# First version of the gated cross-attention and mixture-of-experts block, with five hand-synchronised engine streams and per-engine loops

A Trainium2 kernel in raw Bass, reviewed for correctness before it was run.

## The reference

~~~python
import numpy as np
import jax
import jax.numpy as jnp
def _softmax(x, axis=-1):
    return jax.nn.softmax(x, axis=axis)
def _gelu(x):
    return jax.nn.gelu(x, approximate=True)
def _silu(x):
    return jax.nn.silu(x)
def _sigmoid(x):
    return jax.nn.sigmoid(x)
def _layernorm(x, axis=-1, eps=1e-05):
    m = jnp.mean(x, axis=axis, keepdims=True)
    v = jnp.var(x, axis=axis, keepdims=True)
    return (x - m) / jnp.sqrt(v + eps)
def _scatter_add(tgt, idx, src, axis=0):
    return tgt.at[idx].add(src)
def _segment_sum(src, seg, n):
    return jax.ops.segment_sum(src, seg, n)
kernel_name = 'mk_flamingo_gated_d1_seqx_r8_c08aa6'
def setup_inputs(seed: int=0):
    np.random.seed(seed)
    _w = jnp.asarray
    def _rec_inputs():
        import jax
        import jax.numpy as jnp
        _rk = jax.random.key(seed)
        x = -0.000125 + 0.9999 * jax.random.normal(jax.random.fold_in(_rk, 1), (128, 64, 128), jnp.float32)
        _lenS = 64 - jax.random.randint(jax.random.fold_in(_rk, 7), (128,), 0, max(1, 64 // 4) + 1, jnp.int32)
        _lenS2 = 64 - jax.random.randint(jax.random.fold_in(_rk, 8), (128,), 0, max(1, 64 // 4) + 1, jnp.int32)
        _ctx_1024P = jax.random.normal(jax.random.fold_in(_rk, 11), (128, 16, 128), jnp.float32)
        _ctx_1024c = jax.random.dirichlet(jax.random.fold_in(_rk, 511), 0.3 * jnp.ones((16,), jnp.float32), (128, 64))
        _ctx_1024t = jnp.einsum('bsk,bkd->bsd', _ctx_1024c, _ctx_1024P)
        _ctx_1024t = _ctx_1024t * jax.lax.rsqrt(jnp.mean(jnp.square(_ctx_1024t)) + 1e-12) * 0.953939
        ctx_1024 = -1.52775e-05 + 0.999936 * (_ctx_1024t + 0.3 * jax.random.normal(jax.random.fold_in(_rk, 611), (128, 64, 128), jnp.float32))
        _g = jax.random.normal(jax.random.fold_in(_rk, 9001), (2, 1), jnp.float32)
        _g = jnp.sign(_g) * jnp.maximum(jnp.abs(_g), 1.0) + (_g == 0) * 1.0
        g_xattn = _g[0]
        g_ffn = _g[1]
        return (x, ctx_1024, g_xattn, g_ffn)
    x, ctx_1024, g_xattn, g_ffn = _rec_inputs()
    def _L0_xattn_setup():
        import jax, jax.numpy as jnp
        import numpy as np
        import math
        NHEADS = 16
        CAUSAL = True
        NEG_INF = -1e+18
        key = jax.random.key(seed)
        kq, kk, kv = jax.random.split(key, 3)
        B, S, D = (4, 1024, 128)
        q = jax.random.normal(kq, (B, S, D), dtype=jnp.float32)
        k = jax.random.normal(kk, (B, S, D), dtype=jnp.float32)
        v = jax.random.normal(kv, (B, S, D), dtype=jnp.float32)
        return {'q': q, 'k': k, 'v': v}
    _L0_xattn_all = _L0_xattn_setup()
    _L0_xattn_in = {k: v for k, v in _L0_xattn_all.items() if k in ()}
    del _L0_xattn_all
    def _L0_ffn_setup():
        import jax, jax.numpy as jnp
        import numpy as np
        D, H, E, K, S = (128, 256, 8, 2, 1)
        B, L = (4, 256)
        key = jax.random.key(seed)
        ks = jax.random.split(key, 9)
        std = 0.02
        return {'x': jax.random.normal(ks[0], (B, L, D), dtype=jnp.float32), 'router_w': jax.random.normal(ks[1], (E, D), dtype=jnp.float32) * std, 'experts_bias': jnp.zeros((E,), dtype=jnp.float32), 'w1': jax.random.normal(ks[2], (E, D, H), dtype=jnp.float32) * std, 'w3': jax.random.normal(ks[3], (E, D, H), dtype=jnp.float32) * std, 'w2': jax.random.normal(ks[4], (E, H, D), dtype=jnp.float32) * std, 'sw1': jax.random.normal(ks[5], (S, D, H), dtype=jnp.float32) * std, 'sw3': jax.random.normal(ks[6], (S, D, H), dtype=jnp.float32) * std, 'sw2': jax.random.normal(ks[7], (S, H, D), dtype=jnp.float32) * std}
    _L0_ffn_all = _L0_ffn_setup()
    _L0_ffn_in = {k: v for k, v in _L0_ffn_all.items() if k in ('router_w', 'experts_bias', 'w1', 'w3', 'w2', 'sw1', 'sw3', 'sw2')}
    del _L0_ffn_all
    return {'x': x, 'ctx_1024': ctx_1024, 'g_xattn': g_xattn, 'g_ffn': g_ffn, 'L0_ffn_router_w': _L0_ffn_in['router_w'], 'L0_ffn_experts_bias': _L0_ffn_in['experts_bias'], 'L0_ffn_w1': _L0_ffn_in['w1'], 'L0_ffn_w3': _L0_ffn_in['w3'], 'L0_ffn_w2': _L0_ffn_in['w2'], 'L0_ffn_sw1': _L0_ffn_in['sw1'], 'L0_ffn_sw3': _L0_ffn_in['sw3'], 'L0_ffn_sw2': _L0_ffn_in['sw2']}
def reference(x, ctx_1024, g_xattn, g_ffn, L0_ffn_router_w, L0_ffn_experts_bias, L0_ffn_w1, L0_ffn_w3, L0_ffn_w2, L0_ffn_sw1, L0_ffn_sw3, L0_ffn_sw2):
    import jax
    import jax.numpy as jnp
    def _L0_xattn_ref(q, k, v):
        import jax, jax.numpy as jnp
        import numpy as np
        import math
        NHEADS = 16
        CAUSAL = True
        NEG_INF = -1e+18
        B, S, D = q.shape
        hd = D // NHEADS
        qh = q.reshape(B, S, NHEADS, hd)
        kh = k.reshape(B, S, NHEADS, hd)
        vh = v.reshape(B, S, NHEADS, hd)
        scores = jnp.einsum('bsqd,bskd->bsqk', qh, kh) / math.sqrt(hd)
        if CAUSAL:
            mask = jnp.tril(jnp.ones((NHEADS, NHEADS), dtype=bool))
            scores = jnp.where(mask, scores, jnp.asarray(NEG_INF, scores.dtype))
        attn = jax.nn.softmax(scores, axis=-1)
        out = jnp.einsum('bsqk,bskd->bsqd', attn, vh)
        return out.reshape(B, S, D)
    def _L0_ffn_ref(x, router_w, experts_bias, w1, w3, w2, sw1, sw3, sw2):
        import jax, jax.numpy as jnp
        import numpy as np
        D, H, E, K, S = (128, 256, 8, 2, 1)
        B, L = (4, 256)
        b, l, d = x.shape
        xf = x.reshape(-1, d)
        sg = jnp.einsum('td,sdh->tsh', xf, sw1)
        su = jnp.einsum('td,sdh->tsh', xf, sw3)
        shared_out = jnp.einsum('tsh,shd->td', jax.nn.silu(sg) * su, sw2)
        logits = xf @ router_w.T + experts_bias
        rw, sel = jax.lax.top_k(logits, K)
        rw = jax.nn.softmax(rw.astype(jnp.float32), axis=-1).astype(x.dtype)
        cw = (jax.nn.one_hot(sel, E, dtype=x.dtype) * rw[..., None]).sum(axis=1)
        g = jnp.einsum('td,edh->teh', xf, w1)
        u = jnp.einsum('td,edh->teh', xf, w3)
        eo = jax.nn.silu(g) * u
        moe_out = jnp.einsum('te,teh,ehd->td', cw, eo, w2)
        return (moe_out + shared_out).reshape(b, l, d)
    x = x + jnp.tanh(g_xattn[0]) * _L0_xattn_ref(_layernorm(x, axis=-1), ctx_1024, ctx_1024)
    x = x + jnp.tanh(g_ffn[0]) * _L0_ffn_ref(_layernorm(x, axis=-1), L0_ffn_router_w, L0_ffn_experts_bias, L0_ffn_w1, L0_ffn_w3, L0_ffn_w2, L0_ffn_sw1, L0_ffn_sw3, L0_ffn_sw2)
    return x
_drawn_inputs = setup_inputs
def setup_inputs(seed=0):
    import zlib
    import numpy as np
    out = dict(_drawn_inputs(seed))
    spreads = {'L0_ffn_experts_bias': (0.0, 0.8)}
    factors = {'L0_ffn_router_w': 8.0,
     'L0_ffn_w1': 8.0,
     'L0_ffn_w3': 8.0,
     'L0_ffn_w2': 8.0,
     'L0_ffn_sw1': 8.0,
     'L0_ffn_sw3': 8.0,
     'L0_ffn_sw2': 8.0}
    for name, (base, spread) in spreads.items():
        noise = np.random.default_rng([zlib.crc32(name.encode()), seed]).standard_normal(out[name].shape)
        drawn = base * np.exp(spread * noise) if base else spread * noise
        out[name] = jnp.asarray(drawn.astype(out[name].dtype))
    for name, factor in factors.items():
        out[name] = (out[name] * factor).astype(out[name].dtype)
    return out
~~~

## The kernel

A first version; none has passed the check yet.

The kernel processes 512 tokens per macro step, four per partition, in a loop of two steps per trip with double-buffered input and output. Attention across the 16 heads of a token is laid out by diagonals: GpSimd forms the q·k products, Vector reduces them and forms the weighted values, and TensorE sums the diagonals in PSUM through an identity matmul. A second layer norm feeds a top-2 router and nine experts, the ninth being the shared expert with weight 1. Each handoff between engines, and each dependent pair on one engine other than TensorE, is ordered by a counting semaphore.

~~~python
import concourse.bass as bass
from concourse import mybir
from contextlib import ExitStack
def gated_attention_moe(nc, x, ctx_in, g_xattn, g_ffn, router_w, experts_bias, w1, w3, w2, sw1, sw3, sw2, out):
    fp32 = mybir.dt.float32
    ALU = mybir.AluOpType
    ACT = mybir.ActivationFunctionType
    X = mybir.AxisListType.X
    P = 128
    B, S, D = x.shape
    TOKENS = B * S
    NH = 16
    HD = D // NH
    E, _, H = w1.shape
    NE = E + 1
    HC = H // P
    T = 4
    MACROS = TOKENS // (P * T)
    SCALE = float(HD) ** -0.5
    EPS = 1e-5
    NEG = -1e30
    WIDTH = [(NH - g) * HD for g in range(NH)]
    START = [T * sum(WIDTH[:g]) for g in range(NH)]
    PAIRS = T * sum(WIDTH)
    BLK = P * T * D
    x_f = x.rearrange("b s d -> (b s d)")
    x_v = x.rearrange("b s d -> (b s) d").rearrange("(m p t) d -> p m t d", p=P, t=T)
    c_v = ctx_in.rearrange("b s d -> (b s) d").rearrange("(m p t) d -> p m t d", p=P, t=T)
    o_v = out.rearrange("b s d -> (b s) d").rearrange("(m p t) d -> p m t d", p=P, t=T)
    stack = ExitStack()
    with stack:
        def sb(name, shape, dt=fp32):
            return stack.enter_context(nc.sbuf_tensor(name, shape, dt))
        def pb(name, shape):
            return stack.enter_context(nc.psum_tensor(name, shape, fp32))
        def sem(name):
            return stack.enter_context(nc.semaphore(name))
        w13 = sb("w13", [P, NE, 2 * H])
        w2s = sb("w2s", [P, NE, HC, D])
        rw = sb("rw", [E, D])
        rwT = sb("rwT", [P, E])
        bias = sb("bias", [P, E])
        rev = sb("rev", [P, E])
        ident = sb("ident", [P, P])
        mhalf = sb("mhalf", [P, T])
        eps = sb("eps", [P, T])
        pause = sb("pause", [P, 1])
        gate = sb("gate", [P, 2])
        tg = sb("tg", [P, 2])
        xt = sb("xt", [P, 2, T, D])
        ct = sb("ct", [P, 2, T, D])
        stats = sb("stats", [P, T, 6])
        mv = sb("mv", [P, T, 2])
        ve = sb("ve", [P, T])
        rstd = sb("rstd", [P, T])
        xn = sb("xn", [P, T, D])
        prod = sb("prod", [P, PAIRS])
        pv = sb("pv", [P, PAIRS])
        sc = sb("sc", [P, T, NH, NH])
        ex = sb("ex", [P, T, NH, NH])
        mx = sb("mx", [P, T, NH])
        sm = sb("sm", [P, T, NH])
        rs = sb("rs", [P, T, NH])
        att = sb("att", [P, T, D])
        x1 = sb("x1", [P, T, D])
        xnT = sb("xnT", [P, T, P])
        lg = sb("lg", [P, T, E])
        eq = sb("eq", [P, T, E])
        key = sb("key", [P, T, E])
        oh = sb("oh", [P, 2, T, E])
        lg2 = sb("lg2", [P, T, E])
        m12 = sb("m12", [P, 2, T])
        kk = sb("kk", [P, 2, T])
        dd = sb("dd", [P, 4, T])
        cw = sb("cw", [P, T, NE])
        cw_b = sb("cw_b", [P, T, E])
        sil = sb("sil", [P, H])
        eo = sb("eo", [P, 2, H])
        eoT = sb("eoT", [P, HC, P])
        acc = sb("acc", [P, T, D])
        res = sb("res", [P, 2, T, D])
        ps_o = pb("ps_o", [P, T * D])
        ps_x = pb("ps_x", [P, T * P])
        ps_l = pb("ps_l", [P, T, E])
        ps_g = [pb(f"ps_g{n}", [P, 2 * H]) for n in range(2)]
        ps_e = pb("ps_e", [P, HC * P])
        ps_y = pb("ps_y", [P, D])
        names = ("small pause rwt rwtc w cst ident0 ident gates tanh in0 in1 stats mv ve rstd xn qk score mx sub exp sum rs pv o att x1 "
                 "xnt xntc logit v d dexp cw gu sil eo et etc y acc res out0 out1").split()
        s = {n: sem("s_" + n) for n in names}
        s_in = [s["in0"], s["in1"]]
        s_out = [s["out0"], s["out1"]]
        def heads(ap):
            return ap.rearrange("p t (q d) -> p t q d", d=HD)
        def diag(buf, g):
            return buf[:, START[g]:START[g] + T * WIDTH[g]]
        block = stack.enter_context(nc.Block())
        @block.sync
        def _(sp):
            def load(at, h):
                for src, dst in ((x, xt), (ctx_in, ct)):
                    flat = src.rearrange("b s d -> (b s d)")
                    sp.dma_start(dst[:, h], flat[bass.ds(at, BLK)].rearrange("(p t d) -> p t d", p=P, t=T)).then_inc(s_in[h], 16)
            load(0, 0)
            load(BLK, 1)
            sp.dma_start(rw[:], router_w).then_inc(s["small"], 16)
            sp.dma_start(bias[:], experts_bias.partition_broadcast(P)).then_inc(s["small"], 16)
            sp.dma_start(w13[:, 0:E, 0:H], w1.rearrange("e d h -> d e h")).then_inc(s["w"], 16)
            sp.dma_start(w13[:, 0:E, H:2 * H], w3.rearrange("e d h -> d e h")).then_inc(s["w"], 16)
            sp.dma_start(w13[:, E, 0:H], sw1[0]).then_inc(s["w"], 16)
            sp.dma_start(w13[:, E, H:2 * H], sw3[0]).then_inc(s["w"], 16)
            for e in range(E):
                sp.dma_start(w2s[:, e], w2[e].rearrange("(c p) d -> p c d", p=P)).then_inc(s["w"], 16)
            sp.dma_start(w2s[:, E], sw2[0].rearrange("(c p) d -> p c d", p=P)).then_inc(s["w"], 16)
            with sp.Fori(0, MACROS // 2 - 1) as i:
                for h in range(2):
                    m = sp.snap(2 * i + h)
                    x1_made = sp.snap(2 * i + h + 1)
                    pv_made = sp.snap(NH * (2 * i + h) + NH)
                    res_made = sp.snap(T * (2 * i + h) + T)
                    nxt = sp.snap((2 * i + h + 2) * (P * T * D))
                    now = sp.snap((2 * i + h) * (P * T * D))
                    sp.wait_ge(s["x1"], x1_made)
                    sp.wait_ge(s["pv"], pv_made)
                    load(nxt, h)
                    sp.wait_ge(s["res"], res_made)
                    sp.dma_start(out.rearrange("b s d -> (b s d)")[bass.ds(now, BLK)].rearrange("(p t d) -> p t d", p=P, t=T), res[:, h]).then_inc(s_out[h], 16)
            for m in (MACROS - 2, MACROS - 1):
                sp.wait_ge(s["res"], T * (m + 1))
                sp.dma_start(o_v[:, m], res[:, m % 2]).then_inc(s_out[m % 2], 16)
            sp.wait_ge(s_out[0], 8 * MACROS)
            sp.wait_ge(s_out[1], 8 * MACROS)
        @block.gpsimd
        def _(pool):
            nc.gpsimd.memset(ident[:], 0.0).then_inc(s["ident0"], 1)
            nc.gpsimd.memset(mhalf[:], -0.5).then_inc(s["cst"], 1)
            nc.gpsimd.memset(eps[:], EPS).then_inc(s["cst"], 1)
            pool.wait_ge(s["ident0"], 1)
            nc.gpsimd.affine_select(out=ident[:], in_=ident[:], compare_op=ALU.not_equal, fill=1.0, base=0,
                                    pattern=[[-1, P]], channel_multiplier=1).then_inc(s["ident"], 1)
            def inv_std(n):
                pool.wait_ge(s["mv"], T * (n + 1))
                nc.gpsimd.tensor_tensor(ve[:], mv[:, :, 1], eps[:], ALU.add).then_inc(s["ve"], 1)
                pool.wait_ge(s["ve"], n + 1)
                nc.gpsimd.tensor_tensor(rstd[:], ve[:], mhalf[:], ALU.pow).then_inc(s["rstd"], 1)
            pool.wait_ge(s["cst"], 2)
            with pool.Fori(0, MACROS // 2) as i:
                for h in range(2):
                    m = 2 * i + h
                    inv_std(2 * m)
                    pool.wait_ge(s["xn"], T * (2 * m + 1))
                    pool.wait_ge(s["score"], NH * m)
                    for g in range(NH):
                        nc.gpsimd.tensor_tensor(diag(prod, g).rearrange("p (t w) -> p t w", t=T), xn[:, :, g * HD:],
                                                ct[:, h, :, 0:WIDTH[g]], ALU.mult).then_inc(s["qk"], 1)
                    inv_std(2 * m + 1)
        @block.vector
        def _(dve):
            v = s["v"]
            nc.vector.memset(sc[:], NEG).then_inc(v, 1)
            for e in range(E):
                nc.vector.memset(rev[:, e:e + 1], float(E - e)).then_inc(v, 1)
            nc.vector.memset(cw[:, :, E:NE], 1.0).then_inc(v, 1)
            V0 = E + 2
            dve.wait_ge(v, V0)
            dve.wait_ge(s["tanh"], 1)
            dve.wait_ge(s["small"], 32)
            def norm(src, n):
                for t in range(T):
                    nc.vector.bn_stats(stats[:, t, :], src[:, t, :]).then_inc(s["stats"], 1)
                dve.wait_ge(s["stats"], T * (n + 1))
                dve.wait_ge(s["rstd"], n)
                nc.vector.memset(pause[:], 0.0).then_inc(s["pause"], 1)
                for t in range(T):
                    nc.vector.bn_aggr(mv[:, t, :], stats[:, t, :]).then_inc(s["mv"], 1)
                dve.wait_ge(s["rstd"], n + 1)
                for t in range(T):
                    nc.vector.tensor_scalar(xn[:, t, :], src[:, t, :], mv[:, t, 0:1], rstd[:, t:t + 1],
                                            ALU.subtract, ALU.mult).then_inc(s["xn"], 1)
                dve.wait_ge(s["xn"], T * (n + 1))
            with dve.Fori(0, MACROS // 2) as i:
                for h in range(2):
                    m = 2 * i + h
                    xh, vh = xt[:, h], ct[:, h]
                    dve.wait_ge(s_in[h], 32 * (i + 1))
                    norm(xh, 2 * m)
                    dve.wait_ge(s["pv"], NH * m)
                    for g in range(NH):
                        dve.wait_ge(s["qk"], NH * m + g + 1)
                        nc.vector.tensor_reduce(sc[:, :, g:NH, g], diag(prod, g).rearrange("p (t q d) -> p t q d", t=T, d=HD),
                                                X, ALU.add).then_inc(s["score"], 1)
                    dve.wait_ge(s["score"], NH * (m + 1))
                    nc.vector.reduce_max(mx[:], sc[:], X).then_inc(s["mx"], 1)
                    dve.wait_ge(s["mx"], m + 1)
                    nc.vector.tensor_tensor(ex[:], sc[:], mx[:].unsqueeze(3).broadcast_to([P, T, NH, NH]),
                                            ALU.subtract).then_inc(s["sub"], 1)
                    dve.wait_ge(s["exp"], m + 1)
                    nc.vector.reduce_sum(sm[:], ex[:], X).then_inc(s["sum"], 1)
                    for g in range(NH):
                        dve.wait_ge(s["o"], m)
                        nc.vector.tensor_tensor(
                            diag(pv, g).rearrange("p (t q d) -> p t q d", t=T, d=HD), heads(vh)[:, :, 0:NH - g, :],
                            ex[:, :, g:NH, g].unsqueeze(3).broadcast_to([P, T, NH - g, HD]), ALU.mult).then_inc(s["pv"], 1)
                    dve.wait_ge(s["sum"], m + 1)
                    nc.vector.reciprocal(rs[:], sm[:]).then_inc(s["rs"], 1)
                    dve.wait_ge(s["rs"], m + 1)
                    dve.wait_ge(s["o"], m + 1)
                    nc.vector.tensor_tensor(heads(att[:]), heads(ps_o[:].rearrange("p (t c) -> p t c", t=T)),
                                            rs[:].unsqueeze(3).broadcast_to([P, T, NH, HD]), ALU.mult).then_inc(s["att"], 1)
                    dve.wait_ge(s["att"], m + 1)
                    nc.vector.scalar_tensor_tensor(x1[:], att[:], tg[:, 0:1], xh, ALU.mult, ALU.add).then_inc(s["x1"], 1)
                    dve.wait_ge(s["x1"], m + 1)
                    norm(x1[:], 2 * m + 1)
                    LINKS = 15
                    base = V0 + LINKS * m
                    done = [0]
                    def link(ins):
                        done[0] += 1
                        ins.then_inc(v, 1)
                        dve.wait_ge(v, base + done[0])
                    def over_e(ap):
                        return ap.unsqueeze(2).broadcast_to([P, T, E])
                    dve.wait_ge(s["logit"], T * (m + 1))
                    link(nc.vector.tensor_tensor(lg[:], ps_l[:], bias[:].unsqueeze(1).broadcast_to([P, T, E]), ALU.add))
                    for k, src in enumerate((lg, lg2)):
                        if k == 1:
                            link(nc.vector.scalar_tensor_tensor(lg2[:], oh[:, 0], NEG, lg[:], ALU.mult, ALU.add))
                        link(nc.vector.reduce_max(m12[:, k], src[:], X))
                        link(nc.vector.tensor_tensor(eq[:], src[:], over_e(m12[:, k]), ALU.is_equal))
                        link(nc.vector.tensor_tensor(key[:], eq[:], rev[:].unsqueeze(1).broadcast_to([P, T, E]), ALU.mult))
                        link(nc.vector.reduce_max(kk[:, k], key[:], X))
                        link(nc.vector.tensor_tensor(oh[:, k], key[:], over_e(kk[:, k]), ALU.is_equal))
                    nc.vector.tensor_tensor(dd[:, 0], m12[:, 1], m12[:, 0], ALU.subtract).then_inc(s["d"], 1)
                    dve.wait_ge(s["dexp"], m + 1)
                    link(nc.vector.tensor_scalar(dd[:, 2], dd[:, 1], 1.0, None, ALU.add))
                    link(nc.vector.reciprocal(dd[:, 3], dd[:, 2]))
                    nc.vector.tensor_tensor(dd[:, 2], dd[:, 3], dd[:, 1], ALU.mult).then_inc(s["cw"], 1)
                    dve.wait_ge(s["cw"], 3 * m + 1)
                    nc.vector.tensor_tensor(cw[:, :, 0:E], oh[:, 0], over_e(dd[:, 3]), ALU.mult).then_inc(s["cw"], 1)
                    link(nc.vector.tensor_tensor(cw_b[:], oh[:, 1], over_e(dd[:, 2]), ALU.mult))
                    dve.wait_ge(s["cw"], 3 * m + 2)
                    nc.vector.tensor_tensor(cw[:, :, 0:E], cw[:, :, 0:E], cw_b[:], ALU.add).then_inc(s["cw"], 1)
                    dve.wait_ge(s["cw"], 3 * m + 3)
                    assert done[0] == LINKS
                    for t in range(T):
                        for k in range(NE):
                            n = NE * T * m + NE * t + k
                            dve.wait_ge(s["sil"], n + 1)
                            if t * NE + k >= 2:
                                dve.wait_ge(s["et"], n - 1)
                            nc.vector.tensor_tensor(eo[:, (t * NE + k) % 2], sil[:], ps_g[(t * NE + k) % 2][:, H:], ALU.mult)\
                                .then_inc(s["eo"], 1)
                            dve.wait_ge(s["y"], n + 1)
                            if k:
                                dve.wait_ge(s["acc"], n)
                            base_in = acc[:, t] if k else None
                            if k == 0:
                                nc.vector.tensor_scalar(acc[:, t], ps_y[:], cw[:, t, 0:1], None, ALU.mult).then_inc(s["acc"], 1)
                            else:
                                nc.vector.scalar_tensor_tensor(acc[:, t], ps_y[:], cw[:, t, k:k + 1], base_in, ALU.mult, ALU.add)\
                                    .then_inc(s["acc"], 1)
                        dve.wait_ge(s["acc"], NE * T * m + NE * (t + 1))
                        if t == 0:
                            dve.wait_ge(s_out[h], 16 * i)
                        nc.vector.scalar_tensor_tensor(res[:, h, t], acc[:, t], tg[:, 1:2], x1[:, t], ALU.mult, ALU.add)\
                            .then_inc(s["res"], 1)
                    dve.wait_ge(s["res"], T * (m + 1))
        @block.scalar
        def _(act):
            act.dma_start(gate[:, 0:1], g_xattn.partition_broadcast(P)).then_inc(s["gates"], 16)
            act.dma_start(gate[:, 1:2], g_ffn.partition_broadcast(P)).then_inc(s["gates"], 16)
            act.wait_ge(s["gates"], 32)
            nc.scalar.activation(tg[:], gate[:], ACT.Tanh).then_inc(s["tanh"], 1)
            act.wait_ge(s["rwt"], 1)
            nc.scalar.copy(rwT[:], ps_y[:, 0:E]).then_inc(s["rwtc"], 1)
            with act.Fori(0, MACROS // 2) as i:
                for h in range(2):
                    m = 2 * i + h
                    act.wait_ge(s["sub"], m + 1)
                    nc.scalar.activation(ex[:], ex[:], ACT.Exp, scale=SCALE).then_inc(s["exp"], 1)
                    act.wait_ge(s["xnt"], T * (m + 1))
                    nc.scalar.copy(xnT[:].rearrange("p t c -> p (t c)"), ps_x[:]).then_inc(s["xntc"], 1)
                    act.wait_ge(s["d"], m + 1)
                    nc.scalar.activation(dd[:, 1], dd[:, 0], ACT.Exp).then_inc(s["dexp"], 1)
                    for k in range(NE * T):
                        n = NE * T * m + k
                        act.wait_ge(s["gu"], n + 1)
                        act.wait_ge(s["eo"], n)
                        nc.scalar.activation(sil[:], ps_g[k % 2][:, 0:H], ACT.Silu).then_inc(s["sil"], 1)
                        act.wait_ge(s["et"], n + 1)
                        act.wait_ge(s["y"], n)
                        nc.scalar.copy(eoT[:].rearrange("p c k -> p (c k)"), ps_e[:]).then_inc(s["etc"], 1)
        @block.tensor
        def _(pe):
            pe.wait_ge(s["ident"], 1)
            pe.wait_ge(s["small"], 32)
            pe.wait_ge(s["w"], 16 * (4 + NE))
            nc.tensor.transpose(ps_y[:, 0:E], rw[:], ident[0:E, 0:E]).then_inc(s["rwt"], 1)
            pe.wait_ge(s["rwtc"], 1)
            with pe.Fori(0, MACROS // 2) as i:
                for h in range(2):
                    m = 2 * i + h
                    pe.wait_ge(s["att"], m)
                    for g in range(NH):
                        pe.wait_ge(s["pv"], NH * m + g + 1)
                        last = nc.tensor.matmul(ps_o[:].rearrange("p (t c) -> p t c", t=T)[:, :, g * HD:],
                                                ident[:], diag(pv, g).rearrange("p (t w) -> p t w", t=T),
                                                start=(g == 0), stop=(g == NH - 1))
                    last.then_inc(s["o"], 1)
                    pe.wait_ge(s["xn"], T * (2 * m + 2))
                    pe.wait_ge(s["xntc"], m)
                    for t in range(T):
                        nc.tensor.transpose(ps_x[:, t * P:(t + 1) * P], xn[:, t, :], ident[:]).then_inc(s["xnt"], 1)
                    pe.wait_ge(s["xntc"], m + 1)
                    pe.wait_ge(s["d"], m)
                    for t in range(T):
                        nc.tensor.matmul(ps_l[:, t], xnT[:, t], rwT[:], start=True, stop=True).then_inc(s["logit"], 1)
                    def up(k):
                        if k >= 2:
                            pe.wait_ge(s["eo"], NE * T * m + k - 1)
                        nc.tensor.matmul(ps_g[k % 2][:], xnT[:, k // NE], w13[:, k % NE], start=True, stop=True).then_inc(s["gu"], 1)
                    def turn(k):
                        n = NE * T * m + k
                        pe.wait_ge(s["eo"], n + 1)
                        pe.wait_ge(s["etc"], n)
                        for c in range(HC):
                            last = nc.tensor.transpose(ps_e[:, c * P:(c + 1) * P], eo[:, k % 2, c * P:(c + 1) * P], ident[:])
                        last.then_inc(s["et"], 1)
                    def down(k):
                        n = NE * T * m + k
                        pe.wait_ge(s["etc"], n + 1)
                        pe.wait_ge(s["acc"], n)
                        for c in range(HC):
                            last = nc.tensor.matmul(ps_y[:], eoT[:, c], w2s[:, k % NE, c], start=(c == 0), stop=(c == HC - 1))
                        last.then_inc(s["y"], 1)
                    for k in range(NE * T):
                        up(k)
                        turn(k)
                        down(k)
_INS = ["x", "ctx_1024", "g_xattn", "g_ffn", "L0_ffn_router_w", "L0_ffn_experts_bias", "L0_ffn_w1", "L0_ffn_w3",
        "L0_ffn_w2", "L0_ffn_sw1", "L0_ffn_sw3", "L0_ffn_sw2"]
def kernel(**inputs):
    import numpy as _np
    import concourse.bacc as _bacc
    from concourse import mybir as _mybir
    from concourse.bass_utils import run_bass_kernel_spmd as _run
    nc = _bacc.Bacc("TRN2", target_bir_lowering=False, num_devices=1)
    arrays, args = {}, []
    for name in _INS:
        a = _np.ascontiguousarray(inputs[name])
        arrays[f"in_{name}"] = a
        args.append(nc.dram_tensor(f"in_{name}", a.shape, _mybir.dt.from_np(a.dtype), kind="ExternalInput").ap())
    shape = inputs["x"].shape
    args.append(nc.dram_tensor("out_0", shape, _mybir.dt.float32, kind="ExternalOutput").ap())
    gated_attention_moe(nc, *args)
    r = _run(nc, [arrays], core_ids=[0])
    return r.results[0]["out_0"]
~~~

## The check

The check is the build for the chip, then a run in the instruction-level simulator with its race detector on. The run must end, and the outputs must be finite and agree with the reference within bounds. The ways it can end:

A. it passes
B. a data race: two accesses to the same memory (SBUF, PSUM or DRAM) that nothing orders, a PSUM bank conflict among them
C. a semaphore race: a wait that different increments can meet, or an increment or clear that is not ordered with a wait and can change what the wait sees
D. deadlock or hang: instructions wait on each other for ever, whether the build finds the cycle, the simulator stops, or the run times out
E. NaN or inf turns up in an output or on the way
F. wrong values: finite, but they differ from the reference by more than the check allows
G. a read of memory that was never written or still holds another tile's data, or an access out of bounds
H. the build refuses the kernel: no space, an operand or instruction that the hardware rules do not allow, or a check of the builder such as low-precision accumulation
I. the chip stops the program with an error

## The review, before the run

Sizes: 8192 tokens give `MACROS` = 16, so the compute loops run 8 trips of two steps. SP runs 7 trips (m = 0..13) and finishes m = 14 and 15 outside its loop. `PAIRS` = 4·1088 = 4352, and SBUF use is about 100 KiB per partition. There are seven PSUM tensors for eight banks.

**Input buffers.** `load(nxt, h)` overwrites `xt` and `ct` after waiting for `x1_made` and `pv_made`. The last reader of `xt` is the `x1` instruction. `ct` is read by GpSimd and by the `pv` products, and `pv` follows every `qk` wait. GpSimd does not wait on `s_in`, but its `xn` wait follows Vector's `32 * (i + 1)`. The largest start is (6·2+1+2)·65536, block 15, which is in bounds.

**Output.** `dve.wait_ge(s_out[h], 16 * i)` guards reuse of `res`. Each half gets eight stores, matching `8 * MACROS` = 128. A later store on one semaphore follows the wait on the earlier one.

**Layer norm.** `stats` is waited to T(n+1). `wait_ge(s["rstd"], n)` protects `mv` from GpSimd's earlier read, and `rstd` n+1 covers `mv` and `rstd` before `xn`. Overwriting `xn` at 2m+1 follows all `qk` waits. Overwriting it at the next 2m follows `logit`, hence the transposes. `pause` is written repeatedly and its semaphore is never awaited, but later Vector increments are awaited between two writes, so in-order completion covers it.

**Attention.** Column g of `sc` holds q−k = g. Entries with q < g keep the −1e30 memset, so they become 0 after Exp. `pv` diagonal g pairs V heads 0..15−g with queries g..15 and lands at column `g * HD`. The g = 0 matmul writes all 512 columns with start, so later narrower matmuls add onto set bits, as the Trainium skill's "PSUM — Partial Sum Buffer" describes. `o` and `att` order reuse of `pv` and `ps_o`.

**Router.** Links count 1 + 5 + 6 + 2 + 1 = 15 = `LINKS`; initial increments are 1 + 8 + 1 = 10 = `V0`. `rev` makes ties pick the first index. `cw` rises by three per step and waits match. `pe.wait_ge(s["d"], m)` protects `ps_l`.

**Experts.** 36 items per step is even, so index parity agrees with n. `et >= n - 1` frees `eo[n % 2]`, and `up(k)` waits until item k−2 has left `ps_g`. `etc`, `y` and `acc` protect `ps_e`, `eoT` and `ps_y`. Following item n: gu, sil, eo, et, etc, y, acc. Each wait names an earlier item or the stage before, so no cycle appears. At a step boundary `turn(35)` has waited for all 36 products.

**Semaphore values.** The fastest counters reach 576. Those with several DMA sources (`small` 32, `w` 16·13, `gates` 32, `in` 32 per load) are waited only at their full sums.

**Uninitialised reads and rules.** `cw` column E, all of `rev` and all of `sc` are set before use. No Vector instruction has two PSUM tensor inputs. GpSimd never touches PSUM, and every SBUF operand starts at partition 0. Patterns fit three free dimensions.

**Numerics.** Everything is fp32. The second layer norm and the pair softmax `1/(1+e)` match the reference. A top-2 flip needs a logit gap near 1e-6, which is unlikely over 8192 tokens.

**Least trusted places.** One is bank placement: `ps_l` is 128 bytes and is allocated before the two full-bank `ps_g` tensors. Without bank padding they would straddle banks and be refused. Others are the `ALU.pow` tensor-tensor on GpSimd and the register load from many loop-dependent wait values. No line shown contradicts any of these, but none closes them either.

Chances: A 0.60, B 0.10, C 0.04, D 0.03, E 0.02, F 0.05, G 0.02, H 0.12, I 0.02.

Forecast: A

## The result

The version passed the check.

## Why

The check passed, so the orderings below are a reading of the code. No variant with a wait removed was run, and every slip named here is not run.

**Input halves.** A half of `xt` and `ct` is reloaded only after `sp.wait_ge(s["x1"], x1_made)` and `sp.wait_ge(s["pv"], pv_made)`. These cover the last readers: the residual add for `xt`, and the weighted-value products for `ct`. GpSimd's reads of `ct` come earlier, because Vector takes every `qk` before those products. Without the `x1` wait, the load could overwrite `xt` while the residual add still needs it. Two loads share each input semaphore, but Vector waits for their full sum, `32 * (i + 1)`, and the next pair is issued only after that.

**Diagonal accumulation.** `ps_o` is 512 fp32 columns, exactly one bank. Only g = 0 carries `start=(g == 0)`, and it writes all 512 columns. The narrower diagonals then add onto bits already set. The Trainium skill's "PSUM — Partial Sum Buffer" says a first matmul clears the bits of its bank. A start flag on every diagonal would therefore have replaced partial sums instead of adding to them. `pe.wait_ge(s["att"], m)` keeps the next step from overwriting unread output.

**Scores.** Column g of `sc` holds the pair with q − k = g, and `ex` is read back with the same slice `g:NH, g`. Entries with q < g are never rewritten after the `NEG` memset, so the mask lasts through all 16 steps. An Exp result written back into `sc`, rather than into `ex`, would have turned those entries into 0 and lost the mask for the next step.

**Expert chain.** `sil` and `eoT` are single buffers. `act.wait_ge(s["eo"], n)` holds the next Silu until the previous product has read `sil`, and `act.wait_ge(s["y"], n)` holds the next copy until the previous down projection has read `eoT`. `ps_e` is guarded by `pe.wait_ge(s["etc"], n)` and `ps_y` by `pe.wait_ge(s["acc"], n)`. For `eo`, the guard `if t * NE + k >= 2:` skips the first two items of each step. They are still safe, because Vector has already taken `dve.wait_ge(s["y"], n + 1)` for every earlier item, and `y` follows `etc`, which follows `et`. For `ps_g`, `up` skips its wait for the first two items, but the step before ran `turn(35)`, which waited for all 36 products.

**Counts.** `V0` is 1 + 8 + 1 = 10. The router makes 1 + 5 + 6 + 2 + 1 = 15 linked increments, matching `LINKS`. `cw` rises by three per step. The weight loads are 4 + 8 + 1 = 13, matching `16 * (4 + NE)`. The line `assert done[0] == LINKS` checks the link count while the kernel is built; without it, a `LINKS` one too small would let every later step's waits pass early, and one too large would stop Vector.

**Output.** At trip i, half h has made i stores, so `dve.wait_ge(s_out[h], 16 * i)` protects `res`. SP's loop covers steps 0 to 13 and the tail covers 14 and 15.

**Numerics.** The pair softmax is 1/(1+e) and e/(1+e) with e = exp(second − first), which cannot overflow. `rev` picks the lowest index on ties.

**Not settled.** The pass shows that the PSUM placement was accepted and raised no conflict, but not by what rule the 128-byte `ps_l` was kept from pushing `ps_g` across a bank. It shows that the `ALU.pow` form on GpSimd is accepted, and it gives no error margin.

## On a chip

The Trainium skill's "ScalarE: Activation LUTs" describes Exp, Tanh and Silu as table approximations with per-function error budgets, so the numerical margin on a chip is open; nothing shown gives the simulator's error. Nothing shown says how `ALU.pow` on GpSimd behaves on silicon, and run time was not measured.

## The review in hindsight

The forecast was right. What decided it was working the waits out with numbers: 15 links per step, the `V0` of 10, seven SP trips plus a two-step tail, and the `ps_o` argument that the g = 0 matmul sets every bit first.

Two places were closed too briefly. "`et >= n - 1` frees `eo[n % 2]`" does not mention that the code skips this wait for the first two items of every step. The protection there comes from the earlier `y` waits, through `etc` and `et`. The single `sil` buffer is also not named as a reuse; `act.wait_ge(s["eo"], n)` orders it.

Bank placement, `ALU.pow` and the register load from loop-dependent wait values were left open as the least trusted places. The pass closes all three as far as this check goes, but nothing in the printed code could have done so beforehand.

## What to carry to other kernels

When a hand-synchronised loop skips a wait for its first items, look for the chain of other waits that reaches back into the previous trip, and follow it to the instruction that last read the buffer. When several matmuls of different widths accumulate as one group in one PSUM bank, check that only the first carries the start flag and that an earlier one of the group has written every column that a later one is to add onto; here g = 0 covers them all. Count increments per trip for each semaphore against the base used in its waits.
